# A change to a kernel

A Trainium2 kernel in Tile for eight cores. Each change is traced through the code before it is run; then its result is given, and at the end why.

## The inputs

From the reference program:

~~~python
kernel_name = 'mk_early_fusion_d1_tok_img512_r4_732556'
~~~

The reference program's inputs, by name, type and shape, before any split over the cores:

~~~text
x: bfloat16 [16, 2, 104, 104]
txt: bfloat16 [16, 512, 128]
L0_tok_gamma: bfloat16 [10, 104, 104]
L0_tok_beta: bfloat16 [10, 104, 104]
L0_tok_W: bfloat16 [128, 10, 8, 8]
L0_tok_b: bfloat16 [128]
L0_attn_log_decay: bfloat16 [128]
L0_attn_mix_w: bfloat16 [128, 128]
L0_attn_mix_b: bfloat16 [128]
L0_ffn_Wg: bfloat16 [128, 8]
L0_ffn_Wgu: bfloat16 [8, 128, 512]
L0_ffn_bgu: bfloat16 [8, 512]
L0_ffn_Wd: bfloat16 [8, 256, 128]
L0_ffn_bd: bfloat16 [8, 128]
~~~

## The kernel

This version passes the check below. Parts that the changes do not touch are left out, as marked.

~~~python
from concourse import bass, mybir
F32 = mybir.dt.float32
BF16 = mybir.dt.bfloat16
ACTF = mybir.ActivationFunctionType
ALU = mybir.AluOpType
AX = mybir.AxisListType
NE = 8
GROUPS = [list(range(8))]
def input_shard_spec():
    ax = ("core_a", "core_b", "hbm")
    return {"x": (ax, None, None, None), "txt": (ax, None, None)}
def kernel(tc, ins, outs):
    nc = tc.nc
    x, txt = ins["x"], ins["txt"]
    gamma, beta = ins["L0_tok_gamma"], ins["L0_tok_beta"]
    W, tok_b = ins["L0_tok_W"], ins["L0_tok_b"]
    ld, mixw, mixb = ins["L0_attn_log_decay"], ins["L0_attn_mix_w"], ins["L0_attn_mix_b"]
    Wg, Wgu, bgu = ins["L0_ffn_Wg"], ins["L0_ffn_Wgu"], ins["L0_ffn_bgu"]
    Wd, bd = ins["L0_ffn_Wd"], ins["L0_ffn_bd"]
    out = outs[0]
    with (
        tc.sbuf_pool(name="const", bufs=1) as cp,
        tc.sbuf_pool(name="work", bufs=2) as wp,
        tc.psum_pool(name="ps", bufs=2) as pp,
        tc.tile_pool(name="dram", bufs=1, space=bass.MemoryType.DRAM) as dp,
    ):
        XS = cp.tile([104, 3, 4, 112], BF16, name="XS")
        GB = cp.tile([104, 2, 10, 104], BF16, name="GB")
        Wn = cp.tile([128, 10, 8, 8], BF16, name="Wn")
        TX = cp.tile([128, 2, 4, 128], BF16, name="TX")
        ldb = cp.tile([128, 128], BF16, name="ldb")
        cols = cp.tile([128, 3], BF16, name="cols")
        mwn = cp.tile([128, 128], BF16, name="mwn")
        wg_n = cp.tile([128, NE], BF16, name="wg_n")
        wgr = cp.tile([128, NE, 512], BF16, name="wgr")
# ... lines 36 to 49 stand in the diff
                                fill=0.0, base=0, channel_multiplier=1)
        xh_ = x[:].rearrange("b c h w -> h (b c) w")
        dma = [
# ... lines 53 to 69 stand in the diff
            (nc.sync, bdp[0:NE], bd[:, :]),
        ]
        EN = mybir.EngineType
        order = tc.manual_schedule(engines={EN.SP, EN.Activation, EN.PE, EN.DVE, EN.Pool})
        order.__enter__()
        for eng, dst, src in dma:
            eng.dma_start(out=dst, in_=src)
        def warm(n):
            wt = pp.tile([128, 512], F32, tag="acc", bufs=1, name="warm")
            for k in range(n):
                nc.tensor.matmul(wt[:, 0:256], lhsT=ones_b[:, 0:128], rhs=ones_b[:, 0:256], start=True, stop=True)
        warm(17)
        mh = cp.tile([128, 4], F32, name="mh")
        nc.gpsimd.memset(mh[:], -0.5)
        Aw = cp.tile([104, 2, 128], BF16, name="Aw")
        nc.gpsimd.memset(Aw[:, 1], -2.0)
        nc.gpsimd.affine_select(out=Aw[:, 1], in_=Aw[:, 1], pattern=[[0, 128]], compare_op=ALU.is_ge, fill=-1.0,
                                base=-4, channel_multiplier=1)
        nc.gpsimd.affine_select(out=Aw[:, 1], in_=Aw[:, 1], pattern=[[0, 128]], compare_op=ALU.is_ge, fill=-1.0,
                                base=99, channel_multiplier=-1)
        idf = cp.tile([128, 128], F32, name="idf")
        nc.vector.tensor_copy(out=idf[:], in_=idb[:])
        nc.vector.tensor_scalar(out=Aw[:, 0], in0=Aw[:, 1], scalar1=-2.0, scalar2=1.0, op0=ALU.mult, op1=ALU.add)
        nt = cp.tile([128, 6], F32, name="nt")
        nc.gpsimd.iota(nt[:, 0:4], pattern=[[-1, 4]], base=-169, channel_multiplier=-4,
                       allow_small_or_imprecise_dtypes=True)
        nc.gpsimd.iota(nt[:, 4:6], pattern=[[-128, 2]], base=0, channel_multiplier=-1,
                       allow_small_or_imprecise_dtypes=True)
        spb = cp.tile([128, 128], F32, name="spb")
        spc = cp.tile([128, 1], F32, name="spc")
        ps = cp.tile([128, 6, 128], BF16, name="ps")
        pt = cp.tile([128, 681], F32, name="pt")
        it = cp.tile([128, 512 + 169], F32, name="it")
        XG = cp.tile([104, 4, 13, 10, 8], BF16, name="XG")
        XT = cp.tile([80, 4, 13, 104], BF16, name="XT")
        SQ = cp.tile([104, 4, 104], BF16, name="SQ")
        st = cp.tile([128, 2, 2], F32, name="st")
        sm = cp.tile([128, 8], F32, name="sm")
        Wp = cp.tile([128, 8, 10, 8], BF16, name="Wp")
        WT = cp.tile([80, 8, 128], BF16, name="WT")
        colf = cp.tile([128, 3], F32, name="colf")
        cG = cp.tile([128, 169], F32, name="cG")
        cB = cp.tile([128, 169], F32, name="cB")
        hT = cp.tile([128, 384], F32, name="hT")
# ... lines 114 to 119 stand in the diff
                                  in_=GB[:, k].rearrange("p c (t w) -> p c t w", w=8))
        SH = [(0, 4), (1, 0), (1, 8), (2, 0), (2, 8)]
        def patch_mult(b, s_):
            rb, o = SH[s_]
            nc.vector.tensor_tensor(
# ... lines 125 to 134 stand in the diff
                r.append((k, lo, hi, pxt))
            return r
        def patch_out(eng, k, lo, hi, pxt):
            if eng is nc.scalar:
                nc.scalar.activation(out=XT[:, k, lo:hi], in_=pxt[0:80, 0:hi - lo], func=ACTF.Copy)
            else:
                eng.tensor_copy(out=XT[:, k, lo:hi], in_=pxt[0:80, 0:hi - lo])
        def stat_mm(src):
            pst = pp.tile([128, 4, 104], F32, tag="m", name="pst")
            nc.tensor.matmul(pst[:], lhsT=Aw[:, 0], rhs=src, start=True, stop=False, skip_group_check=True)
            nc.tensor.matmul(pst[:, :, 0:4], lhsT=Aw[:, 1], rhs=src[:, :, 0:4], start=False, stop=False,
                             skip_group_check=True)
            nc.tensor.matmul(pst[:, :, 100:104], lhsT=Aw[:, 1], rhs=src[:, :, 100:104], start=False, stop=True,
                             skip_group_check=True)
            return pst
        def stat_sum(k, pst):
            nc.vector.tensor_reduce(out=st[:, k], in_=pst[:].rearrange("p (b c) w -> p b (c w)", b=2), axis=AX.X,
                                    op=ALU.add)
        NPIX = 10.0 * 104 * 104
        def stat_fin():
            nc.vector.tensor_scalar(out=sm[:, 0:2], in0=st[:, 0], scalar1=1.0 / NPIX, scalar2=None, op0=ALU.mult)
            nc.vector.tensor_tensor(out=sm[:, 6:8], in0=sm[:, 0:2], in1=sm[:, 0:2], op=ALU.mult)
            nc.vector.tensor_scalar(out=sm[:, 2:4], in0=st[:, 1], scalar1=1.0 / NPIX, scalar2=1e-7, op0=ALU.mult,
                                    op1=ALU.add)
            nc.vector.tensor_tensor(out=sm[:, 2:4], in0=sm[:, 2:4], in1=sm[:, 6:8], op=ALU.subtract)
            nc.gpsimd.tensor_tensor(out=sm[:, 4:6], in0=sm[:, 2:4], in1=mh[:, 0:2], op=ALU.pow)
        def conv(dst, k, n):
            for q in range(8):
                nc.tensor.matmul(dst.rearrange("p b (y t) -> p b y t", t=13), lhsT=WT[:, q],
                                 rhs=XT[:, k:k + n].rearrange("p b t (y h) -> p b y t h", h=8)[:, :, :, :, q],
                                 start=q == 0, stop=q == 7)
        def ln_tiles(key):
            return (wp.tile([128, 4, 6], F32, tag="bs", name="bs" + key),
                    wp.tile([128, 4, 2], F32, tag="mv", bufs=3, name="mv" + key),
                    wp.tile([128, 4], F32, tag="ve", name="ve" + key),
                    wp.tile([128, 4], F32, tag="rs", bufs=3, name="rs" + key))
        def ln_stats(src, ln, lo, hi):
            bs, mv, ve, rs = ln
            for i in range(lo, hi):
                nc.vector.bn_stats(out=bs[:, i], in_=src[:, i])
            for i in range(lo, hi):
                nc.vector.bn_aggr(out=mv[:, i], in_=bs[:, i])
            nc.vector.tensor_scalar(out=ve[:, lo:hi], in0=mv[:, lo:hi, 1], scalar1=1e-5, scalar2=None, op0=ALU.add)
            nc.gpsimd.tensor_tensor(out=rs[:, lo:hi], in0=ve[:, lo:hi], in1=mh[:, lo:hi], op=ALU.pow)
        def neg_mean(eng, ln, lo, hi, key):
            nm = wp.tile([128, 4], F32, tag="nm", name="nm" + key)
            if eng is nc.vector:
                eng.scalar_tensor_tensor(out=nm[:, lo:hi], in0=ln[1][:, lo:hi, 0], scalar=-1.0, in1=ln[3][:, lo:hi],
                                         op0=ALU.mult, op1=ALU.mult)
            else:
                eng.tensor_tensor(out=nm[:, lo:hi], in0=ln[1][:, lo:hi, 0], in1=ln[3][:, lo:hi], op=ALU.mult)
                eng.tensor_scalar(out=nm[:, lo:hi], in0=nm[:, lo:hi], scalar1=-1.0, scalar2=None, op0=ALU.mult)
            return nm
        def apply_act(dst, src, ln, nm, lo, hi):
            for i in range(lo, hi):
                nc.scalar.activation(out=dst(i), in_=src(i), func=ACTF.Identity, scale=ln[3][:, i:i + 1],
                                     bias=nm[:, i:i + 1])
# ... lines 192 to 203 stand in the diff
            nc.tensor.transpose(out=ph[:, 1], in_=hP[:, b], identity=idf[:])
            return ph
        def image_center(b, ph, ln):
            xh = wp.tile([128, 2, 128], F32, tag="xh", name="xhI")
            for i in range(2):
                nc.vector.scalar_tensor_tensor(out=xh[:, i], in0=ph[:, i], scalar=ln[1][:, i, 0:1], in1=ps[:, 4 + i],
                                               op0=ALU.subtract, op1=ALU.mult)
            return xh
        def image_u(b, xh, ln):
            for i in range(2):
                nc.vector.tensor_scalar(out=uI[b][:, i], in0=xh[:, i], scalar1=ln[3][:, i:i + 1], scalar2=None,
                                        op0=ALU.mult)
        def image_carry(b):
            pca = pp.tile([128, 1], F32, tag="m", name="pca")
            for i in range(2):
                nc.tensor.matmul(pca[:], lhsT=uI[b][:, i], rhs=ones_b[:, 0:1], start=i == 0, stop=i == 1)
            return pca
        def text_tr(b, tag, n):
            ptt = pp.tile([128, 512], BF16, tag=tag, bufs=n, name="ptt")
            for j in range(4):
                nc.tensor.transpose(out=ptt[:, j * 128:(j + 1) * 128], in_=TX[:, b, j], identity=idb[:])
            return ptt
        def text_cum(b, tag, n):
            pc = pp.tile([128, 512], F32, tag=tag, bufs=n, name=f"pcT{b}")
            for j in range(4):
                nc.tensor.matmul(pc[:], lhsT=uT[b][:, j], rhs=trit[:, j].rearrange("p a b -> p (a b)"), start=j == 0,
                                 stop=j == 3)
# ... lines 231 to 241 stand in the diff
            def __init__(self, key, tiles, N, hterm):
                self.key, self.tiles, self.N, self.hterm, self.n = key, tiles, N, hterm, len(tiles)
                n = self.n
                self.y = cp.tile([128, n * 128], BF16, name="y" + key)
                self.x2 = cp.tile([128, 4, 128], BF16, name="x2" + key)
                self.cb = cp.tile([128, 4, 128], BF16, name="cb" + key)
                self.h2 = cp.tile([128, 4, 128], F32, name="h2" + key)
                self.xb = cp.tile([128, N], BF16, name="xb" + key)
                self.cT = cp.tile([128, N], BF16, name="cT" + key)
                self.bc = cp.tile([128, NE, N], BF16, name="bc" + key)
                self.cD = dp.tile([NE, N], BF16, name="cD" + key)
                self.o = cp.tile([128, n, 128], BF16, name="o" + key)
                self.ln = None
            def init(self):
                nc.gpsimd.memset(self.x2[:, :, 0:1], 1.0)
                nc.gpsimd.memset(self.cb[:], 0.0)
            def mix_h(self, tag, nb):
                self.pm = pp.tile([128, 4, 128], F32, tag=tag, bufs=nb, name="pm" + self.key)
                self.pl = pp.tile([128, 4, NE], F32, tag=tag, bufs=nb, name="pl" + self.key)
                for dst, rb, rf in ((self.pm, idb[:], idf[:]), (self.pl, wg_n[:], wgf[:])):
                    for i in range(self.n):
                        lh, r = self.hterm(i, rb, rf)
                        nc.tensor.matmul(dst[:, i], lhsT=lh, rhs=r, start=i == 0, stop=False, skip_group_check=True)
                        nc.tensor.matmul(dst[:, i], lhsT=MBC[:], rhs=rb, start=False, stop=False,
                                         skip_group_check=True)
            def mix_y(self, lo, hi):
                for i in range(lo, hi):
                    nc.tensor.matmul(self.pm[:, i], lhsT=self.y[:, i * 128:(i + 1) * 128], rhs=mwT[:], start=False,
                                     stop=i == self.n - 1, skip_group_check=True)
            def gate_y(self):
                for i in range(self.n):
                    for r in (Mh, Ml):
                        nc.tensor.matmul(self.pl[:, i], lhsT=self.y[:, i * 128:(i + 1) * 128], rhs=r[:], start=False,
                                         stop=i == self.n - 1 and r is Ml, skip_group_check=True)
            def stats(self, lo, hi):
                if self.ln is None:
                    self.ln = ln_tiles("2" + self.key)
                ln_stats(self.pm, self.ln, lo, hi)
            def norm_dve(self, lo, hi):
                for i in range(lo, hi):
                    nc.vector.tensor_scalar(out=self.x2[:, i, 1:128], in0=self.pm[:, i, 1:128],
                                            scalar1=self.ln[1][:, i, 0:1], scalar2=self.ln[3][:, i:i + 1],
                                            op0=ALU.subtract, op1=ALU.mult)
            def norm_act(self, nm, lo, hi):
                apply_act(lambda i: self.x2[:, i, 1:128], lambda i: self.pm[:, i, 1:128], self.ln, nm, lo, hi)
            def gate1(self, eng):
                n, B = self.n, [128, self.n, NE]
                lg, mx, hs, dl, mk = (wp.tile([128, 4, w], F32, tag=t, name=t + self.key)[:, 0:n]
                                      for t, w in (("lg", NE), ("mx", 8), ("hs", 1), ("dl", NE), ("mk", NE)))
                self.g = lg, mx, hs, dl, mk
                eng.tensor_tensor(out=mk, in0=self.ln[1][:, 0:n, 0:1].to_broadcast(B),
                                  in1=sWg[:].rearrange("p (o c) -> p o c", o=1).to_broadcast(B), op=ALU.mult)
# ... lines 294 to 296 left out
            def gate2(self, eng):
                n, B = self.n, [128, self.n, NE]
                lg, mx, hs, dl, mk = self.g
                eng.tensor_tensor(out=hs, in0=mx[:, :, 0:1], in1=mx[:, :, 1:2], op=ALU.add)
                eng.tensor_scalar(out=hs, in0=hs, scalar1=0.5, scalar2=None, op0=ALU.mult)
                eng.tensor_tensor(out=dl, in0=lg, in1=hs.to_broadcast(B), op=ALU.subtract)
                eng.tensor_tensor(out=dl, in0=dl,
                                  in1=self.ln[3][:, 0:n].rearrange("p (a o) -> p a o", o=1).to_broadcast(B),
                                  op=ALU.mult)
                nc.scalar.activation(out=dl, in_=dl, func=ACTF.Tanh)
                nc.vector.tensor_tensor(out=mk, in0=lg, in1=mx[:, :, 1:2].to_broadcast(B), op=ALU.is_ge)
            def gate3(self, eng):
                lg, mx, hs, dl, mk = self.g
                eng.tensor_scalar(out=dl, in0=dl, scalar1=0.5, scalar2=0.5, op0=ALU.mult, op1=ALU.add)
                eng.tensor_tensor(out=self.cb[:, 0:self.n, 0:NE], in0=dl, in1=mk, op=ALU.mult)
            def tr(self, src, tag, nb):
                p = pp.tile([128, 512], BF16, tag=tag, bufs=nb, name="px" + self.key)
                for i, (o, m) in enumerate(self.tiles):
                    nc.tensor.transpose(out=p[:, o:o + m], in_=src[0:m, i], identity=idb[0:m, 0:m])
                return p
            def xb_out(self, p):
                nc.scalar.activation(out=self.xb[:], in_=p[:, 0:self.N], func=ACTF.Copy)
            def h2_out(self):
                nc.scalar.activation(out=self.h2[:, 0:self.n], in_=self.pm[:, 0:self.n], func=ACTF.Copy)
            def cT_out(self, p):
                nc.vector.tensor_copy(out=self.cT[:], in_=p[:, 0:self.N])
            def bounce(self, lo):
                nc.sync.dma_start(out=self.cD[:], in_=self.cT[0:NE, :])
                for e in range(lo, NE, 2):
                    nc.sync.dma_start(out=self.bc[:, e:e + 2], in_=self.cD[e:e + 2, :].partition_broadcast(128))
# ... lines 327 to 332 stand in the diff
        pst1 = stat_mm(SQ[:])
        patch_mult(0, 0)
# ... lines 335 to 405 stand in the diff
        Mh = cp.tile([128, NE], BF16, name="Mh")
# ... lines 407 to 457 stand in the diff
        GT[0].norm_act(nm2, 2, 4)
        GT[0].gate2(nc.vector)
        sel = cp.tile([128, 4, 128], BF16, name="sel")
        nc.gpsimd.tensor_copy(out=sel[:], in_=idb[:, 0:4].rearrange("p (e o) -> p e o", o=1).to_broadcast([128, 4, 128]))
        pf = [fold_mm(e) for e in (4, 5)]
# ... lines 463 to 473 stand in the diff
            g = pp.tile([128, 512], F32, tag="g", name="g" + G.key)
            nc.tensor.matmul(g[:, 0:G.N], lhsT=wgu[:, e, c * 128:c * 128 + 128], rhs=G.xb[:], start=True, stop=True)
            s = wp.tile([128, 512], BF16, tag="s", bufs=3, name="s" + G.key)
# ... lines 477 to 487 stand in the diff
                    nc.scalar.activation(out=pbs[:, 0:G.N], in_=pb[:, 0:G.N], func=ACTF.Copy)
                    nc.gpsimd.tensor_tensor(out=xc[:, 0:G.N], in0=pbs[:, 0:G.N], in1=G.xb[:], op=ALU.mult)
            else:
                nc.gpsimd.tensor_tensor(out=xc[:, 0:G.N], in0=G.bc[:, e], in1=G.xb[:], op=ALU.mult)
            xcs[G.key, e] = xc
        def u_mm(k):
            G, e, c = units[k]
            u = pp.tile([128, 512], F32, tag="u", bufs=3, name="u" + G.key)
            nc.tensor.matmul(u[:, 0:G.N], lhsT=wgu[:, e, 256 + c * 128:384 + c * 128], rhs=xcs[G.key, e][:, 0:G.N],
                             start=True, stop=True)
            h = wp.tile([128, 512], BF16, tag="h", bufs=4, name="h" + G.key)
            nc.vector.tensor_tensor(out=h[:, 0:G.N], in0=u[:, 0:G.N], in1=gs.pop(k)[:, 0:G.N], op=ALU.mult)
            hs_[k] = h
        def d_mm(k):
            G, e, c = units[k]
            if e == 0 and c == 0:
                G.acc = pp.tile([128, 4, 128], F32, tag="acc", bufs=1, name="acc" + G.key)
                for i, (o, m) in enumerate(G.tiles):
                    nc.tensor.matmul(G.acc[0:m, i], lhsT=G.cT[:, o:o + m], rhs=bdp[:], start=i == 0, stop=False,
                                     skip_group_check=True)
            h = hs_.pop(k)
            last = e == NE - 1 and c == 1
            for i, (o, m) in enumerate(G.tiles):
                nc.tensor.matmul(G.acc[0:m, i], lhsT=h[:, o:o + m], rhs=wd[:, e, c], start=False,
                                 stop=last and i == G.n - 1, skip_group_check=True)
            if last:
# ... lines 514 to 520 stand in the diff
        def gather(dst, src):
            with tc.collective(replica_groups=GROUPS, shared_outs=[dst[:]], sems=1) as cc:
                (recv,) = cc.sems
                cc.remote_dma_broadcast_einops(dst[:], src, remote_sem=recv, repeat="R p f -> S p R f")
                cc.wait_inc(recv, 16, acquire=[dst[:]])
        def send_text(b):
            gather(aT[b], GT[b].o[:].rearrange("p i c -> p (i c)"))
            nc.sync.dma_start(
                out=out[:].rearrange("(r b) t c -> b r t c", b=2)[b, :, 169:681].rearrange("r (p j) c -> p r (j c)", j=4),
                in_=aT[b][:])
        def send_image():
            gather(aI, GI.o[:].rearrange("p i c -> p (i c)"))
            for (b, t0, t1, i, p0, p1) in ((0, 0, 128, 0, 0, 128), (0, 128, 169, 1, 0, 41), (1, 0, 87, 1, 41, 128),
                                           (1, 87, 169, 2, 0, 82)):
                nc.sync.dma_start(out=ov[b, t0:t1], in_=aI[p0:p1, :, i * 128:(i + 1) * 128])
        GT[0].send = lambda: send_text(0)
        GT[1].send = lambda: send_text(1)
        GI.send = send_image
        S = {}
# ... lines 540 to 571 stand in the diff
                                           op0=ALU.add, op1=ALU.mult)
        def pre_6(G):
            G.mix_h("m", 2)
# ... lines 575 to 598 stand in the diff
                                        compare_op=ALU.is_ge, fill=0.0, base=-128 * i, channel_multiplier=-1)
            nc.gpsimd.memset(GI.y[:, 338:384], 0.0)
            GI.init()
        def i_1():
            S["pc"] = pp.tile([128, 2, 169], F32, tag="m", name="pcI")
            for b in range(2):
                for i in range(2):
                    nc.tensor.matmul(S["pc"][:, b], lhsT=uI[b][:, i], rhs=tri[:, i], start=b == 0 and i == 0,
                                     stop=b == 1 and i == 1, skip_group_check=True)
# ... lines 608 to 641 stand in the diff
~~~

## The check

Each version is built for the chip and then run in the instruction-level simulator with its race detector on. The run must end, and the outputs must be finite and agree with the reference within bounds. A version can fail by a data race, a semaphore race, a deadlock, NaN or inf, wrong values, a read of memory that it has not written, or a refusal by the build. The simulator fills memory that was never written with NaN and refuses most reads of bytes that still belong to an earlier tile. Tile gives a tile its slot at its first write; tiles of one tag take their slots in the order in which the code first writes them, while other ready work may be reordered; a deadlock over slots is found when the kernel is built.

## Change 1, to the kernel above

~~~diff
--- before.py
+++ after.py
@@ -36,14 +36,12 @@
         wgu = cp.tile([128, NE, 512], BF16, name="wgu")
         wd = cp.tile([128, NE, 2, 128], BF16, name="wd")
         bdp = cp.tile([128, 128], BF16, name="bdp")
-        bgp = cp.tile([128, 512], BF16, name="bgp")
         nc.vector.memset(XS[96:104, 1], 0.0)
         nc.vector.memset(XS[0:4, 2], 0.0)
         nc.gpsimd.memset(XS[:, :, :, 0:4], 0.0)
         nc.gpsimd.memset(XS[:, :, :, 108:112], 0.0)
         ones_b = cp.tile([128, 512], BF16, name="ones_b")
         nc.vector.memset(ones_b[:], 1.0)
-        nc.gpsimd.memset(bgp[:], 0.0)
         nc.gpsimd.memset(bdp[:], 0.0)
         idb = cp.tile([128, 128], BF16, name="idb")
         nc.gpsimd.affine_select(out=idb[:], in_=ones_b[:, 0:128], pattern=[[-1, 128]], compare_op=ALU.is_equal,
@@ -53,17 +51,16 @@
             (nc.scalar, GB[:, 0], gamma[:].rearrange("c h w -> h c w")),
             (nc.sync, XS[:, 0, :, 4:108], xh_),
             (nc.sync, ldb[:], ld[:].partition_broadcast(128)),
+            (nc.sync, cols[:, 0:1], ld[:].rearrange("(p o) -> p o", o=1)),
             (nc.scalar, GB[:, 1], beta[:].rearrange("c h w -> h c w")),
             (nc.sync, XS[0:100, 1, :, 4:108], xh_[4:104]),
             (nc.sync, XS[4:104, 2, :, 4:108], xh_[0:100]),
             (nc.sync, Wn[:].rearrange("e c h w -> e (c h w)"), W[:].rearrange("e c h w -> e (c h w)")),
             (nc.sync, TX[:], txt[:].rearrange("b (p j) c -> p b j c", j=4)),
-            (nc.sync, cols[:, 0:1], ld[:].rearrange("(p o) -> p o", o=1)),
             (nc.sync, cols[:, 1:2], tok_b[:].rearrange("(p o) -> p o", o=1)),
             (nc.sync, cols[:, 2:3], mixb[:].rearrange("(p o) -> p o", o=1)),
             (nc.sync, mwn[:], mixw[:, :]),
             (nc.sync, wg_n[:], Wg[:, :]),
-            (nc.sync, bgp[0:NE], bgu[:, :]),
             (nc.sync, wgr[:, 0:4], Wgu[0:4].rearrange("e d h -> d e h")),
             (nc.sync, wgr[:, 4:8], Wgu[4:8].rearrange("e d h -> d e h")),
             (nc.sync, wd[:], Wd[:].rearrange("e (c h) d -> h e c d", c=2)),
@@ -114,6 +111,7 @@
         hP = cp.tile([128, 2, 128], F32, name="hP")
         cc_ = cp.tile([128, 2, 169], F32, name="cc_")
         carry = cp.tile([128, 2], F32, name="carry")
+        dum = cp.tile([128, 1], F32, name="dum")
         X0 = XS[:, 0, :, 4:108]
         def patch_copy(k):
             nc.gpsimd.tensor_copy(out=XG[:, 2 + k].rearrange("p t c w -> p c t w"),
@@ -125,10 +123,10 @@
                 out=XG[:, b, :, 2 * s_:2 * s_ + 2].rearrange("p t c w -> p c t w"),
                 in0=XS[:, rb, 2 * b:2 * b + 2, o:o + 104].rearrange("p c (t w) -> p c t w", w=8),
                 in1=GB[:, 0, 2 * s_:2 * s_ + 2].rearrange("p c (t w) -> p c t w", w=8), op=ALU.mult)
-        def patch_tr(k):
+        def patch_tr(k, tags):
             r = []
-            for lo, hi in ((0, 7), (7, 13)):
-                pxt = pp.tile([128, 7, 104], BF16, tag="u", bufs=3, name="pxt")
+            for (lo, hi), (tag, nb) in zip(((0, 7), (7, 13)), tags):
+                pxt = pp.tile([128, 7, 104], BF16, tag=tag, bufs=nb, name="pxt")
                 for t in range(lo, hi):
                     nc.tensor.transpose(out=pxt[0:80, t - lo], in_=XG[:, k, t].rearrange("p c w -> p (c w)"),
                                         identity=idb[0:104, 0:104])
@@ -192,12 +190,14 @@
         uI = [cp.tile([128, 2, 128], BF16, name=f"uI{b}") for b in range(2)]
         uT = [cp.tile([128, 4, 128], BF16, name=f"uT{b}") for b in range(2)]
         TT = cp.tile([128, 2, 512], BF16, name="TT")
-        def image_h(b, pxc):
+        def image_c(b):
             nc.vector.scalar_tensor_tensor(out=cc_[:, b], in0=cG[:], scalar=sm[:, 6 + b:7 + b], in1=cB[:],
                                            op0=ALU.mult, op1=ALU.add)
+        def image_h(b, pxc):
             nc.vector.scalar_tensor_tensor(out=hT[:, b * 169:(b + 1) * 169], in0=pxc[:, 0],
                                            scalar=sm[:, 4 + b:5 + b], in1=cc_[:, b], op0=ALU.mult, op1=ALU.add)
-            nc.scalar.activation(out=hP[:, b, 0:41], in_=hT[:, b * 169 + 128:b * 169 + 169], func=ACTF.Copy)
+            nc.vector.scalar_tensor_tensor(out=hP[:, b, 0:41], in0=pxc[:, 0, 128:169], scalar=sm[:, 4 + b:5 + b],
+                                           in1=cc_[:, b, 128:169], op0=ALU.mult, op1=ALU.add)
         def image_tr(b):
             ph = pp.tile([128, 2, 128], F32, tag="m", name="ph")
             nc.tensor.transpose(out=ph[:, 0], in_=hT[:, b * 169:b * 169 + 128], identity=idf[:])
@@ -231,11 +231,12 @@
             return pc
         def fold_mm(e):
             pf = pp.tile([128, 512], F32, tag="u", bufs=3, name="pf")
-            nc.tensor.matmul(pf[:], lhsT=fold[:], rhs=wgr[:, e], start=True, stop=False)
-            nc.tensor.matmul(pf[:], lhsT=se0[:, e], rhs=bgp[:], start=False, stop=True)
+            nc.tensor.matmul(pf[:], lhsT=fold[:], rhs=wgr[:, e], start=True, stop=True)
             return pf
         def fold_out(e, pf):
             nc.scalar.activation(out=wgu[:, e], in_=pf[:], func=ACTF.Copy)
+            if e % 4 == 3:
+                nc.sync.dma_start(out=wgu[0:1, e - 3:e + 1], in_=bgu[e - 3:e + 1].rearrange("(o e) h -> o e h", o=1))
         TIL = [(128 * j, 128) for j in range(4)]
         TII = [(0, 128), (128, 128), (256, 82)]
         class Group:
@@ -327,6 +328,7 @@
         GT = [Group(f"T{b}", TIL, 512, lambda i, rb, rf, b=b: (TT[:, b, i * 128:(i + 1) * 128], rb))
               for b in range(2)]
         GI = Group("I", TII, 338, lambda i, rb, rf: (hT[:, i * 128:(i + 1) * 128], rf))
+        U, GG, MM, AC = ("u", 3), ("g", 2), ("m", 2), ("acc", 1)
         patch_copy(0)
         nc.vector.tensor_tensor(out=SQ[:], in0=X0, in1=X0, op=ALU.mult)
         pst0 = stat_mm(X0)
@@ -335,71 +337,77 @@
         patch_mult(1, 0)
         stat_sum(0, pst0)
         nc.scalar.activation(out=spb[:], in_=ldb[:], func=ACTF.Softplus, scale=-1.0)
+        nc.scalar.activation(out=spc[:], in_=cols[:, 0:1], func=ACTF.Softplus, scale=-1.0)
+        nc.scalar.activation(out=dum[:], in_=mh[:, 0:1], func=ACTF.Exp)
         warm(2)
-        tg = patch_tr(2)
-        nc.gpsimd.iota(it[:, 512:681], pattern=[[1, 169]], base=-680, channel_multiplier=0,
-                       allow_small_or_imprecise_dtypes=True)
+        tg = patch_tr(2, (U, U))
+        nc.gpsimd.memset(hP[:], 0.0)
+        nc.gpsimd.memset(hT[:, 338:384], 0.0)
         patch_copy(1)
-        for s_ in (1, 2):
-            patch_mult(0, s_)
-        for s_ in (3, 4):
+        for s_ in range(1, 5):
             patch_mult(0, s_)
         patch_out(nc.scalar, *tg[0])
         patch_out(nc.scalar, *tg[1])
-        warm(4)
-        tb = patch_tr(3)
-        ti = patch_tr(0)
-        patch_out(nc.scalar, *tb[0])
-        patch_out(nc.vector, *tb[1])
+        warm(2)
+        tb = patch_tr(3, (U, AC))
+        ti = patch_tr(0, (GG, GG))
         stat_sum(1, pst1)
         nc.gpsimd.tensor_copy(out=Wp[:], in_=Wn[:].rearrange("e c h w -> e h c w"))
         patch_out(nc.vector, *ti[0])
-        patch_out(nc.scalar, *ti[1])
-        nc.scalar.activation(out=spc[:], in_=cols[:, 0:1], func=ACTF.Softplus, scale=-1.0)
+        patch_out(nc.scalar, *tb[0])
+        patch_out(nc.scalar, *tb[1])
+        pw = pp.tile([128, 8, 128], BF16, tag="m", name="pw")
+        for k in range(8):
+            nc.tensor.transpose(out=pw[0:80, k], in_=Wp[:, k].rearrange("e c w -> e (c w)"), identity=idb[:])
+        patch_out(nc.vector, *ti[1])
+        nc.vector.tensor_copy(out=WT[:], in_=pw[0:80])
         stat_fin()
-        pw = []
-        for q in range(2):
-            pw.append(pp.tile([128, 4, 128], BF16, tag="g", name="pw"))
-            for k in range(4):
-                nc.tensor.transpose(out=pw[q][0:80, k], in_=Wp[:, q * 4 + k].rearrange("e c w -> e (c w)"),
-                                    identity=idb[:])
-        for q in range(2):
-            nc.vector.tensor_copy(out=WT[:, q * 4:q * 4 + 4], in_=pw[q][0:80])
-        nc.vector.scalar_tensor_tensor(out=sm[:, 6:8], in0=sm[:, 0:2], scalar=-1.0, in1=sm[:, 4:6], op0=ALU.mult,
-                                       op1=ALU.mult)
-        nc.gpsimd.iota(it[:, 0:512], pattern=[[1, 4], [4, 128]], base=-511, channel_multiplier=0,
-                       allow_small_or_imprecise_dtypes=True)
-        nc.vector.tensor_copy(out=colf[:], in_=cols[:])
         pgb = pp.tile([128, 2, 169], F32, tag="g", name="pgb")
         conv(pgb[:], 2, 2)
         pxc0 = pp.tile([128, 1, 169], F32, tag="g", name="pxc")
         conv(pxc0[:], 0, 1)
-        for i in (4, 5, 0, 1):
-            nc.scalar.activation(out=ps[:, i], in_=spb[:], func=ACTF.Exp, scale=nt[:, i:i + 1])
-        lnT0 = ln_tiles("T0")
-        ln_stats(TX[:, 0], lnT0, 0, 4)
-        nc.gpsimd.memset(hP[:], 0.0)
-        nc.gpsimd.memset(hT[:, 338:384], 0.0)
-        nc.scalar.activation(out=cG[:], in_=pgb[:, 0], func=ACTF.Copy)
-        nc.scalar.activation(out=cB[:], in_=pgb[:, 1], func=ACTF.Identity, bias=colf[:, 1:2])
+        nc.vector.tensor_copy(out=colf[:], in_=cols[:])
         trit = cp.tile([128, 4, 4, 128], BF16, name="trit")
-        for j in range(4):
+        def text_mask(j):
             nc.gpsimd.affine_select(out=trit[:, j].rearrange("p a b -> p (a b)"), in_=ones_b[:],
                                     pattern=[[1, 4], [4, 128]], compare_op=ALU.is_ge, fill=0.0, base=-j,
                                     channel_multiplier=-4)
-        ptt = text_tr(0, "u", 3)
+        lnT0 = ln_tiles("T0")
+        ln_stats(TX[:, 0], lnT0, 0, 4)
+        nc.gpsimd.iota(it[:, 0:512], pattern=[[1, 4], [4, 128]], base=-511, channel_multiplier=0,
+                       allow_small_or_imprecise_dtypes=True)
+        nc.gpsimd.iota(it[:, 512:681], pattern=[[1, 169]], base=-680, channel_multiplier=0,
+                       allow_small_or_imprecise_dtypes=True)
+        nc.vector.scalar_tensor_tensor(out=sm[:, 6:8], in0=sm[:, 0:2], scalar=-1.0, in1=sm[:, 4:6], op0=ALU.mult,
+                                       op1=ALU.mult)
+        for i in (4, 5):
+            nc.scalar.activation(out=ps[:, i], in_=spb[:], func=ACTF.Exp, scale=nt[:, i:i + 1])
+        nc.scalar.activation(out=cG[:], in_=pgb[:, 0], func=ACTF.Copy)
+        nc.scalar.activation(out=cB[:], in_=pgb[:, 1], func=ACTF.Identity, bias=colf[:, 1:2])
+        for i in (0, 1):
+            nc.scalar.activation(out=ps[:, i], in_=spb[:], func=ACTF.Exp, scale=nt[:, i:i + 1])
+        ptt = text_tr(0, "m", 2)
         for s_ in range(1, 5):
             patch_mult(1, s_)
+        image_c(0)
         image_h(0, pxc0)
+        nmT0 = neg_mean(nc.vector, lnT0, 0, 4, "T0")
+        xhb = [wp.tile([128, 4, 128], BF16, tag="xhb", name=f"xhT{b}") for b in range(2)]
+        apply_act(lambda i: xhb[0][:, i], lambda i: TX[:, 0, i], lnT0, nmT0, 0, 2)
         for i in (2, 3):
             nc.scalar.activation(out=ps[:, i], in_=spb[:], func=ACTF.Exp, scale=nt[:, i:i + 1])
-        nmT0 = neg_mean(nc.vector, lnT0, 0, 4, "T0")
-        xhb = wp.tile([128, 4, 128], BF16, tag="xhb", name="xhT0")
-        apply_act(lambda i: xhb[:, i], lambda i: TX[:, 0, i], lnT0, nmT0, 0, 4)
+        apply_act(lambda i: xhb[0][:, i], lambda i: TX[:, 0, i], lnT0, nmT0, 2, 4)
+        t1i = patch_tr(1, (U, U))
+        warm(2)
         ph0 = image_tr(0)
-        t1i = patch_tr(1)
+        text_mask(0)
+        lnT1 = ln_tiles("T1")
+        for i in (0, 1):
+            nc.vector.bn_stats(out=lnT1[0][:, i], in_=TX[:, 1, i])
         lnI0 = ln_tiles("I0")
         ln_stats(ph0, lnI0, 0, 2)
+        for j in (1, 2, 3):
+            text_mask(j)
         xI0 = image_center(0, ph0, lnI0)
         mwT = cp.tile([128, 128], BF16, name="mwT")
         MBC = cp.tile([128, 128], BF16, name="MBC")
@@ -407,51 +415,51 @@
         Ml = cp.tile([128, NE], BF16, name="Ml")
         sWg = cp.tile([128, NE], F32, name="sWg")
         wgf = cp.tile([128, NE], F32, name="wgf")
-        nc.gpsimd.tensor_copy(out=MBC[:], in_=cols[:, 2:3].to_broadcast([128, 128]))
-        nc.gpsimd.tensor_copy(out=wgf[:], in_=wg_n[:])
-        pmw = pp.tile([128, 128], BF16, tag="m", name="pmw")
+        pmw = pp.tile([128, 128], BF16, tag="g", name="pmw")
         nc.tensor.transpose(out=pmw[:], in_=mwn[:], identity=idb[:])
-        nc.vector.tensor_copy(out=mwT[:], in_=pmw[:])
-        pM = pp.tile([128, 2, NE], F32, tag="m", name="pM")
+        pM = pp.tile([128, 2, NE], F32, tag="g", name="pM")
         nc.tensor.matmul(pM[:, 0], lhsT=mwn[:], rhs=wg_n[:], start=True, stop=True)
         nc.tensor.matmul(pM[:, 1], lhsT=ones_b[:, 0:128], rhs=wg_n[:], start=True, stop=True)
-        nc.vector.tensor_tensor(out=uT[0][:], in0=xhb[:], in1=ps[:, 0:4], op=ALU.mult)
+        warm(4)
+        nc.vector.tensor_tensor(out=uT[0][:, 0:2], in0=xhb[0][:, 0:2], in1=ps[:, 0:2], op=ALU.mult)
+        nc.vector.tensor_copy(out=mwT[:], in_=pmw[:])
+        nc.vector.tensor_copy(out=Mh[:], in_=pM[:, 0])
+        nc.vector.tensor_tensor(out=uT[0][:, 2:4], in0=xhb[0][:, 2:4], in1=ps[:, 2:4], op=ALU.mult)
         image_u(0, xI0, lnI0)
-        nc.vector.tensor_copy(out=Mh[:], in_=pM[:, 0])
         nc.vector.tensor_tensor(out=Ml[:], in0=pM[:, 0], in1=Mh[:], op=ALU.subtract)
         nc.vector.tensor_copy(out=sWg[:], in_=pM[:, 1])
         nc.scalar.activation(out=TT[:, 0], in_=ptt[:], func=ACTF.Copy)
         nc.scalar.activation(out=pt[:, 0:512], in_=it[:, 0:512], func=ACTF.Exp, scale=spc[:])
+        nc.gpsimd.tensor_copy(out=MBC[:], in_=cols[:, 2:3].to_broadcast([128, 128]))
+        nc.gpsimd.tensor_copy(out=wgf[:], in_=wg_n[:])
         GT[0].init()
         fold = cp.tile([128, 128], BF16, name="fold")
         nc.gpsimd.tensor_copy(out=fold[:], in_=idb[:])
         nc.gpsimd.memset(fold[0:1, :], -1.0)
         nc.gpsimd.memset(fold[:, 0:1], 0.0)
-        se0 = cp.tile([128, NE, 128], BF16, name="se0")
-        nc.gpsimd.memset(se0[:], 0.0)
-        nc.gpsimd.tensor_copy(out=se0[:, :, 0:1], in_=idb[:, 0:NE].rearrange("p (e o) -> p e o", o=1))
         pc0 = text_cum(0, "g", 2)
         pca0 = image_carry(0)
         nc.vector.tensor_copy(out=carry[:, 0:1], in_=pca0[:])
-        patch_out(nc.scalar, *t1i[0])
         GT[0].mix_h("m", 2)
         for h in (0, 256):
             nc.vector.scalar_tensor_tensor(out=GT[0].y[:, h:h + 256], in0=pc0[:, h:h + 256], scalar=carry[:, 0:1],
                                            in1=pt[:, h:h + 256], op0=ALU.add, op1=ALU.mult)
-        pf = [fold_mm(e) for e in (0, 1)]
+        patch_out(nc.scalar, *t1i[0])
+        patch_out(nc.scalar, *t1i[1])
+        nc.scalar.activation(out=pt[:, 512:681], in_=it[:, 512:681], func=ACTF.Exp, scale=spc[:])
+        nc.scalar.activation(out=dum[:], in_=mh[:, 0:1], func=ACTF.Silu)
+        pf = [fold_mm(0)]
         GT[0].mix_y(0, 2)
         GT[0].mix_y(2, 4)
         GT[0].gate_y()
-        patch_out(nc.scalar, *t1i[1])
-        for e in (0, 1):
-            fold_out(e, pf[e])
+        fold_out(0, pf[0])
         GT[0].stats(0, 2)
         GT[0].stats(2, 4)
         pxc1 = pp.tile([128, 1, 169], F32, tag="g", name="pxc")
         conv(pxc1[:], 1, 1)
-        pf = [fold_mm(e) for e in (2, 3)]
-        for e in (2, 3):
-            fold_out(e, pf[e - 2])
+        pf = [fold_mm(e) for e in (1, 2, 3)]
+        for e in (1, 2, 3):
+            fold_out(e, pf[e - 1])
         GT[0].gate1(nc.vector)
         GT[0].norm_dve(0, 2)
         nm2 = neg_mean(nc.vector, GT[0].ln, 0, 4, "2T0")
@@ -463,11 +471,12 @@
         px = GT[0].tr(GT[0].x2, "u", 3)
         GT[0].xb_out(px)
         GT[0].gate3(nc.vector)
+        image_c(1)
         image_h(1, pxc1)
-        for e in (4, 5):
-            fold_out(e, pf[e - 4])
+        for i in (2, 3):
+            nc.vector.bn_stats(out=lnT1[0][:, i], in_=TX[:, 1, i])
         units = [(G, e, c) for G in (GT[0], GT[1], GI) for e in range(NE) for c in range(2)]
-        NSEL = {"T0": 4, "T1": 0, "I": 0}
+        NSEL = {"T0": 4, "T1": 2, "I": 2}
         gs, hs_, xcs, pbs = {}, {}, {}, {}
         def g_mm(k):
             G, e, c = units[k]
@@ -477,11 +486,11 @@
             nc.scalar.activation(out=s[:, 0:G.N], in_=g[:, 0:G.N], func=ACTF.Silu)
             gs[k] = s
         def xc_make(G, e):
-            xc = wp.tile([128, 512], BF16, tag="xc", bufs=3, name="xc" + G.key)
+            xc = wp.tile([128, 512], BF16, tag="xc", bufs=4, name="xc" + G.key)
             if e < NSEL[G.key]:
                 pb = pp.tile([128, 512], F32, tag="m", name="pb" + G.key)
                 nc.tensor.matmul(pb[:, 0:G.N], lhsT=sel[:, e], rhs=G.cT[:], start=True, stop=True)
-                if e == 0:
+                if G.key == "T0" and e < 2:
                     nc.vector.tensor_tensor(out=xc[:, 0:G.N], in0=pb[:, 0:G.N], in1=G.xb[:], op=ALU.mult)
                 else:
                     pbs = wp.tile([128, 512], BF16, tag="pbs", name="pbs" + G.key)
@@ -514,7 +523,6 @@
                 for lo, hi, m in ((0, 4, 128),) if G.n == 4 else ((0, 2, 128), (2, 3, 82)):
                     nc.vector.tensor_tensor(out=G.o[0:m, lo:hi], in0=G.acc[0:m, lo:hi], in1=G.h2[0:m, lo:hi],
                                             op=ALU.add)
-                G.send()
         aI = cp.tile([128, 8, 384], BF16, name="aI")
         aT = [cp.tile([128, 8, 512], BF16, name=f"aT{b}") for b in range(2)]
         ov = out[:].rearrange("(r b) t c -> b t r c", b=2)
@@ -540,32 +548,30 @@
         def t1_0():
             nc.gpsimd.memset(GI.o[:], 0.0)
             GT[0].bounce(4)
-            GT[0].h2_out()
             S["ph"] = image_tr(1)
-            S["lnT"] = ln_tiles("T1")
-            S["pf"] = [fold_mm(6)]
-            fold_out(6, S["pf"][0])
+            for i in range(4):
+                nc.vector.bn_aggr(out=lnT1[1][:, i], in_=lnT1[0][:, i])
+            nc.vector.tensor_scalar(out=lnT1[2][:], in0=lnT1[1][:, :, 1], scalar1=1e-5, scalar2=None, op0=ALU.add)
+            nc.gpsimd.tensor_tensor(out=lnT1[3][:], in0=lnT1[2][:], in1=mh[:], op=ALU.pow)
+            for e in (4, 5):
+                fold_out(e, pf[e - 4])
         def t1_1():
             S["lnI"] = ln_tiles("I1")
             ln_stats(S["ph"], S["lnI"], 0, 2)
             S["xh"] = image_center(1, S["ph"], S["lnI"])
+            S["nm"] = neg_mean(nc.vector, lnT1, 0, 4, "T1")
+            GT[1].init()
         def t1_2():
-            ln_stats(TX[:, 1], S["lnT"], 0, 4)
+            apply_act(lambda i: xhb[1][:, i], lambda i: TX[:, 1, i], lnT1, S["nm"], 0, 2)
             image_u(1, S["xh"], S["lnI"])
-            S["pf"] = [fold_mm(7)]
-            fold_out(7, S["pf"][0])
-            GT[1].init()
+            S["ptt"] = text_tr(1, "m", 2)
+            nc.scalar.activation(out=TT[:, 1], in_=S["ptt"][:], func=ACTF.Copy)
+            GT[0].h2_out()
         def t1_3():
-            S["nm"] = neg_mean(nc.vector, S["lnT"], 0, 4, "T1")
+            apply_act(lambda i: xhb[1][:, i], lambda i: TX[:, 1, i], lnT1, S["nm"], 2, 4)
             S["pca"] = image_carry(1)
             nc.vector.tensor_copy(out=carry[:, 1:2], in_=S["pca"][:])
-            S["xhb"] = wp.tile([128, 4, 128], BF16, tag="xhb", name="xhT1")
-            apply_act(lambda i: S["xhb"][:, i], lambda i: TX[:, 1, i], S["lnT"], S["nm"], 0, 2)
-            S["ptt"] = text_tr(1, "m", 2)
-            nc.scalar.activation(out=TT[:, 1], in_=S["ptt"][:], func=ACTF.Copy)
-        def t1_4():
-            apply_act(lambda i: S["xhb"][:, i], lambda i: TX[:, 1, i], S["lnT"], S["nm"], 2, 4)
-            nc.vector.tensor_tensor(out=uT[1][:], in0=S["xhb"][:], in1=ps[:, 0:4], op=ALU.mult)
+            nc.vector.tensor_tensor(out=uT[1][:], in0=xhb[1][:], in1=ps[:, 0:4], op=ALU.mult)
         def t1_5():
             S["pc"] = text_cum(1, "m", 2)
             nc.vector.scalar_tensor_tensor(out=GT[1].y[:], in0=S["pc"][:], scalar=carry[:, 1:2], in1=pt[:, 0:512],
@@ -575,24 +581,27 @@
         def pre_7(G):
             G.mix_y(0, G.n)
             G.gate_y()
+        def pre_7b(G):
             G.stats(0, G.n)
         def pre_8(G):
+            S["nm"] = neg_mean(nc.gpsimd, G.ln, 0, G.n, "2" + G.key)
             G.gate1(nc.gpsimd)
-            S["nm"] = neg_mean(nc.gpsimd, G.ln, 0, G.n, "2" + G.key)
         def pre_9(G):
             G.gate2(nc.gpsimd)
             G.norm_act(S["nm"], 0, 2)
         def pre_10(G):
             G.norm_act(S["nm"], 2, G.n)
             G.gate3(nc.gpsimd)
+        def pre_10b(G):
             G.h2_out()
         def pre_11(G):
             S["px"] = G.tr(G.x2, "m", 2)
+            S["pcb"] = G.tr(G.cb, "m", 2)
+        def pre_12(G):
+            G.cT_out(S["pcb"])
             G.xb_out(S["px"])
-        def pre_12(G):
-            S["pcb"] = G.tr(G.cb, "m", 2)
-            G.cT_out(S["pcb"])
-            G.bounce(0)
+            G.bounce(2)
+        tri = cp.tile([128, 2, 169], BF16, name="tri")
         def i_0():
             for i in range(2):
                 nc.gpsimd.affine_select(out=tri[:, i], in_=ones_b[:, 0:169], pattern=[[1, 169]],
@@ -608,34 +617,39 @@
             nc.vector.tensor_tensor(
                 out=GI.y[:, 0:338].rearrange("p (b t) -> p b t", b=2), in0=S["pc"][:],
                 in1=pt[:, 512:681].rearrange("p (o t) -> p o t", o=1).to_broadcast([128, 2, 169]), op=ALU.mult)
-        tri = cp.tile([128, 2, 169], BF16, name="tri")
-        nc.scalar.activation(out=pt[:, 512:681], in_=it[:, 512:681], func=ACTF.Exp, scale=spc[:])
         def pre(G):
-            return [lambda f=f: f(G) for f in (pre_6, pre_7, pre_8, pre_9, pre_10, pre_11, pre_12)]
+            return [lambda f=f: f(G) for f in (pre_6, pre_7, pre_7b, pre_8, pre_9, pre_10, pre_10b, pre_11, pre_12)]
+        def f_last():
+            f = [fold_mm(e) for e in (6, 7)]
+            for e in (6, 7):
+                fold_out(e, f[e - 6])
         extra = {}
-        steps = [t1_0, t1_1, t1_2, t1_3, t1_4, t1_5] + pre(GT[1])
-        for k, f in enumerate(steps):
-            extra[k] = f
+        for k, f in enumerate([t1_0, t1_1, t1_2, t1_3, t1_5] + pre(GT[1])):
+            extra.setdefault(k, []).append(f)
+        extra[6].append(f_last)
         for k, f in enumerate([i_0, i_1] + pre(GI)):
-            extra[17 + k] = f
+            extra.setdefault(17 + k, []).append(f)
+        extra.setdefault(29, []).append(lambda: GT[0].send())
+        extra.setdefault(37, []).append(lambda: GT[1].send())
         g_mm(0)
         g_mm(1)
-        pcb = GT[0].tr(GT[0].cb, "m", 2)
+        pcb = GT[0].tr(GT[0].cb, "u", 3)
         GT[0].cT_out(pcb)
-        xc_make(GT[0], 0)
+        for e in range(3):
+            xc_make(GT[0], e)
         for k in range(len(units) + 2):
             if k < len(units):
                 G, e, c = units[k]
                 if k + 1 < len(units) and k:
                     g_mm(k + 1)
-                if c == 0:
-                    if e + 1 < NE:
-                        xc_make(G, e + 1)
-                    elif k + 2 < len(units):
-                        xc_make(units[k + 2][0], 0)
+                if c == 0 and k and e + 2 < NE:
+                    xc_make(G, e + 2)
+                if e == 7 and k + 2 < len(units):
+                    xc_make(units[k + 2][0], c)
                 u_mm(k)
             if k >= 2:
                 d_mm(k - 2)
-            if k in extra:
-                extra[k]()
+            for f in extra.get(k, ()):
+                f()
+        GI.send()
         order.__exit__(None, None, None)
~~~

### Trace

1. Hunks in order.
 - `bgp` and its memset and load go. The `cols[:, 0:1]` load moves up. New `dum` [128,1].
 - `patch_tr` takes (tag, bufs) pairs. `image_h` splits into `image_c` and `image_h`, and hP is now written on VectorE from `pxc`.
 - `fold_mm` is one matmul; `fold_out` adds a DMA of `bgu` into row 0 of `wgu`. `U, GG, MM, AC` are named.
 - The prologue is reordered: tb1 goes to `acc`, ti to `g`, `pw` to `m` as one tile, `ptt` to `m`, `pmw`/`pM` to `g`. `lnT1` and both `xhb` tiles are made early. `se0` goes.
 - `fold_out` 4,5 moves to `t1_0`, and folds 6,7 to `f_last`. NSEL becomes 4/2/2, `xc` gets bufs 4, and xc runs two experts ahead.
 - `G.send()` leaves `d_mm` for extras 29 and 37 and the end. `extra` holds lists, `pre` has nine steps, `bounce(2)` replaces `bounce(0)`, and pcb of T0 moves to `u`.

2. Does the bias still reach `wgu`? `nc.gpsimd.memset(fold[:, 0:1], 0.0)` comes after the -1 row, so row 0 of every `pf` is 0 and `fold_out` writes 0 there. The DMA then puts `bgu[e-3:e+1]`, shape [1,4,512], into `wgu[0:1, e-3:e+1]`, the same shape. The old `se0` term added `bgu[e]` to that same row, and `x2[:, :, 0:1]` is 1.0. The values agree.

3. Is that DMA ordered? It fires at e=3 and e=7. Calls run 0; 1,2,3; then 4,5 in `t1_0`; 6,7 in `f_last`. The DMA at e=3 follows four ACT writes of those bytes, and Tile tracks the overwrite. `g_mm(0)` comes later. The DMA at e=7 is issued in extra 6; the first reader of expert 4 is `g_mm(8)`, issued at k=7. It precedes its reader by one iteration. The load stays on sync without a cast, as the removed `bgp` load did.

4. PSUM space: acc 1 + u 3 + g 2 + m 2 = 8 banks. `pw` is 8*128*2 = 2048 bytes, exactly one bank; pxt is 1456 bytes. The transposes write even, aligned runs and accumulate nothing, so clearing bits in the bank costs nothing.

5. Do u slots deadlock? Order: tg0, tg1, tb0, t1i0, t1i1, pf0, pf1..3, pf4, pf5, px, pcb, u(0). pf4 and pf5 stay live until `t1_0`, at the end of k=0. px is freed by `xb_out`, pcb takes that slot and is freed by `cT_out`, then u(0) takes it. A fixed rotation would instead send pcb to pf4's slot: its release, `fold_out(4)` on ACT, sits behind the pbs copy of expert 2, which needs cT. That would be a cycle.

6. Which rule holds? The slots are taken from a free pool. The passing code shows it too: pm, pl, pcb all used `m` with two slots, pm was held to `h2_out` in the old `t1_0`, and ACT had the pbs copy of expert 1 before that. Rotation would have locked there. So pcb takes px's slot, and the u chain moves with one slot until `t1_0`.

7. m slots with `h2_out` moved to `t1_2`. pm holds one slot through k=2. The other carries, in turn: pl (freed in the `gate1` region, partly left out but unchanged), pb0, pb1 (freed by VectorE), pb2 (freed by the ACT copy), ph in `t1_0` (freed by `image_center` in `t1_1`), pb3 at k=2 (ACT copy), ptt in `t1_2` (TT copy), then pm goes. Each release stands in program order before the next first write. The in-order engines never wait on something behind themselves.

8. Earlier m: pst0 and pst1 are freed by `stat_sum` before pw; pw by the WT copy; ptt by the TT copy; ph0 by `image_center(0)`; pca0 by the carry copy. pm and pl need both slots, and all releases are above them. For T1: pl goes at k=8, pm at k=11, px and pcb are written at k=12 and read at k=13, pb comes at k=14. For GI the same steps run at 19 to 27, and pb at k=30.

9. g and acc: ti0 and ti1 are freed by VectorE, then pgb and pxc0, freed by cG/cB and `image_h(0)`; then pmw and pM, freed by mwT, Mh, Ml, sWg, all before pc0. tb1 in acc is read by ACT before the next `warm(2)`. No crossing remains.

10. Indices of xc. The prologue makes 0,1,2. k=2 makes 3, k=4 makes 4, k=10 makes 7. k=14 (e=7, c=0) makes T1 0, k=15 T1 1, k=16 T1 2. k=30, 31 make GI 0, 1. At k=46, k+2=48 fails the test. Every expert is made once. At k=2 xc0..xc3 fill four slots; xc4 at k=4 reuses xc0's, whose readers were k=0 and 1.

11. Are the operands there? T1's `cT` and `xb` are written in pre_12 at k=13; the first readers outside pre_12 are at k=14 and `g_mm(16)` at k=15. `bounce(2)` fills bc 2..7, and experts 0,1 use sel because NSEL is 2. T0 has NSEL 4 and `bounce(4)`; xc4 is made at k=4 after `t1_0`. GI is ready at 27. The GpSimd multiply reads pbs in SBUF, not PSUM.

12. LayerNorm tiles: bs has two slots. lnT1's is held from the early `bn_stats` of 0,1 until `bn_aggr` in `t1_0`; I0 and 2T0 use the other serially. All four columns are written (0,1, then 2,3 before the unit loop). mv and rs have three slots: at `t1_1` T1, I1 and at most 2T0, whose readers are earlier. nm has two, and nm2 is done by then. xhT1 is first written in `t1_2`, and read whole in `t1_3` after columns 2,3.

13. New reads: hP's memset and hT's tail memset precede `image_h`. hP gets the same formula on pxc columns 128:169, with one PSUM tensor input, which VectorE allows. `image_c` precedes each `image_h`. spc comes after the `cols` load; colf before cB. `it[:, 512:681]` is set by iota before its Exp. `ps[:, 4:6]` precedes `image_center`. `tri` is assigned before `i_0` runs. `dum` reads mh, memset earlier.

14. Sends: T0's last `d_mm(15)` runs at k=17, its send at 29; T1's `d_mm(31)` at k=33, its send at 37; GI's `d_mm(47)` at k=49, then `GI.send()`. All cores take the same order, with a semaphore per collective. SBUF shrinks by bgp and se0 (3 KiB) against 1 KiB more xc.

15. Weighing: no fault was followed to an end. The riskiest new access is pcb in `u` while pf4 and pf5 are held; the slot freed by `GT[0].xb_out(px)` closes it. The row-0 DMA is closed by `extra[6].append(f_last)` ahead of `g_mm(8)`. The forecast is that the version should pass, with some residue for slot order and lines left out.

Verdict before the run: it passes the check (chance of passing: 86 in 100).

### Result

The version passed the check.

## Why change 1 passed

A near version read memory that it had not written, or went out of bounds:

~~~text
concourse.bass_interp.WorkerFailure: Worker process crashed during simulation: 1 (exit code 1), 2 (exit code 1), 3 (exit code 1), 4 (exit code 1), 5 (exit code 1), 6 (exit code 1), 7 (exit code 1), 8 (exit code 1)
Worker 1 raised RuntimeError: Attempt to read data for sbuf tensor cTT1_218 (id: 62) accessed memory that's uninitialized
(The other workers' errors are in this exception's `raised`, and on stderr.)
~~~

From that version to this one:

~~~diff
--- before.py
+++ after.py
@@ -643,10 +643,8 @@
                 if k + 1 < len(units) and k:
                     g_mm(k + 1)
-                if c == 0 and (k or e == 0):
-                    if e + 2 < NE:
-                        if k:
-                            xc_make(G, e + 2)
-                    elif k + 4 < len(units):
-                        xc_make(units[k + 4][0], units[k + 4][1])
+                if c == 0 and k and e + 2 < NE:
+                    xc_make(G, e + 2)
+                if e == 7 and k + 2 < len(units):
+                    xc_make(units[k + 2][0], c)
                 u_mm(k)
             if k >= 2:
~~~

The tightest place is the hand-over from one group to the next in the `xc_make` schedule. `NSEL` is now 2 for T1, so `xc_make(GT[1], 0)` runs a matmul with `rhs=G.cT[:]`. Only `G.cT_out(S["pcb"])` in `pre_12` writes that tile. Five text steps and nine from `pre` put `pre_12(GT[1])` at `extra[13]`, run at the end of trip 13.

The passing lines are `if e == 7 and k + 2 < len(units):` and `xc_make(units[k + 2][0], c)`. They make T1's expert 0 at k=14 and expert 1 at k=15, after that write.

The near version looked four units ahead. At k=12 (e=6, c=0) `e + 2 < NE` fails, so its else arm calls `xc_make(GT[1], 0)`. The matmul is then written before `cT_out` and has no earlier writer to depend on. The message names `cTT1_218`, tile `"cT" + "T1"`, as uninitialized, which fits that read. GI would have been served even there: its `cT` is written at k=27 and the call would come at k=28 (not run).

The rule, from the code and the message: a read written before its tile's only write gets no wait for it, and the simulator refuses most reads of unwritten bytes, this matmul's among them. The pass shows nothing about a chip.

The trace in hindsight. The forecast was right. Steps 10 and 11 decided it: T1's expert 0 is made at k=14, after `cT` is written at k=13, and GI's pair at k=30 and 31 after k=27. Those numbers recount correctly. Step 15 ranked the `u` slots as the riskiest access, while the near run failed at the place that step 11 closed. Step 7 rested partly on the left-out lines of `gate1`. The inference of a free pool in step 6 is consistent with the build going through, which also settles the doubt about slot order in step 15.

To carry over. When a change makes an operand further ahead across a group boundary in a software-pipelined loop, compute the trip of the call and the trip of the step that writes each tile it reads. Check whether the selection constant sends that call down the path that reads the tile.
